# A change to a kernel

A Trainium2 kernel in Tile. Each change is traced through the code before it is run; then its result is given, and at the end why.

## The inputs

From the reference program:

~~~python
kernel_name = 'mk_gnn_preln_d1_gnn_r8_851e41'
_drawn_inputs = setup_inputs
def setup_inputs(seed: int=0):
    np.random.seed(seed)
    _w = jnp.asarray
    def _rec_inputs():
        import jax
        import jax.numpy as jnp
        _gk = jax.random.key(seed)
        x = -0.000202 + 1 * jax.random.normal(jax.random.fold_in(_gk, 1), (12500, 128), jnp.float32)
        src = jax.random.randint(jax.random.fold_in(_gk, 2), (200000,), 0, 12500, jnp.int32)
        dst = jnp.minimum((12500 * jax.random.uniform(jax.random.fold_in(_gk, 3), (200000,)) ** 2.0).astype(jnp.int32), 99999)
        _o = jnp.argsort(dst, stable=True)
        src = src[_o]
        dst = dst[_o]
        edge_attr_64 = 0.000155561 + 1.00019 * jax.random.normal(jax.random.fold_in(_gk, 11), (200000, 64), jnp.float32)
        return (x, src, dst, edge_attr_64)
    x, src, dst, edge_attr_64 = _rec_inputs()
    def _L0_gnn_setup():
        import jax, jax.numpy as jnp
        import numpy as np
        N_NODES, N_EDGES = (6250, 75000)
        NODE_DIM, EDGE_DIM = (128, 64)
        H, HD = (4, 32)
        key = jax.random.key(seed)
        k = jax.random.split(key, 6)
        node_features = jax.random.normal(k[0], (N_NODES, NODE_DIM), jnp.float32)
        edge_indices = jax.random.randint(k[1], (2, N_EDGES), 0, N_NODES, jnp.int32)
        edge_features = jax.random.normal(k[2], (N_EDGES, EDGE_DIM), jnp.float32)
        W_node = jax.random.normal(k[3], (H * HD, NODE_DIM), jnp.float32) / np.sqrt(NODE_DIM).astype(np.float32)
        W_edge = jax.random.normal(k[4], (H * HD, EDGE_DIM), jnp.float32) / np.sqrt(EDGE_DIM).astype(np.float32)
        a = jax.random.normal(k[5], (H, 3 * HD), jnp.float32)
        return {'node_features': node_features, 'edge_indices': edge_indices, 'edge_features': edge_features, 'W_node': W_node, 'W_edge': W_edge, 'a': a}
    _L0_gnn_all = _L0_gnn_setup()
    _L0_gnn_in = {k: v for k, v in _L0_gnn_all.items() if k in ('W_node', 'W_edge', 'a')}
    del _L0_gnn_all
    return {'x': x, 'src': src, 'dst': dst, 'edge_attr_64': edge_attr_64, 'L0_gnn_W_node': _L0_gnn_in['W_node'], 'L0_gnn_W_edge': _L0_gnn_in['W_edge'], 'L0_gnn_a': _L0_gnn_in['a']}
def setup_inputs(seed=0):
    import zlib
    import numpy as np
    out = dict(_drawn_inputs(seed))
    spreads = {}
    factors = {}
    for name, (base, spread) in spreads.items():
        noise = np.random.default_rng([zlib.crc32(name.encode()), seed]).standard_normal(out[name].shape)
        drawn = base * np.exp(spread * noise) if base else spread * noise
        out[name] = jnp.asarray(drawn.astype(out[name].dtype))
    for name, factor in factors.items():
        out[name] = (out[name] * factor).astype(out[name].dtype)
    return out
~~~

## The kernel

This version passes the check below. Parts that the changes do not touch are left out, as marked.

~~~python
# ... lines 1 to 4 stand in the diff
from concourse.masks import make_identity
from concourse._compat import with_exitstack
F32 = mybir.dt.float32
BF16 = mybir.dt.bfloat16
I32 = mybir.dt.int32
AF = mybir.ActivationFunctionType
OP = mybir.AluOpType
AX = mybir.AxisListType
P = 128
H, HD = 4, 32
HW = HD + 1
D = H * HD
# ... lines 17 to 19 left out
R_CNT, R_SRC, ROW = H * HW, H * HW + 1, H * HW + 5
J = 4
GE = J * P
NE = GE - 1
WIDE, NARROW = 112, 80
QG = 4
SBG = 16
PIECES = 3
SIDE = PIECES * H
NODE_T = 9
AT_ONCE = 4
RAW, MORE = 4, 2
QUADS = 8
ROWS_FROM, ROWS_AHEAD, ROW_BUFS = 6, 7, 3
# ... lines 34 to 40 stand in the diff
    return [(i, min(step, total - i)) for i in range(0, total, step)]
def class_of(q):
    return next(c[1:] for c in CLASSES if c[0] is None or q < c[0])
def node_windows(G):
    return [(q, g0 + i, k) for q, (g0, m) in enumerate(blocks(G, QG))
            for i, k in blocks(m, class_of(q)[0])]
@with_exitstack
def kernel_body(
    ctx: ExitStack,
    tc: tile.TileContext,
# ... lines 51 to 65 left out
):
# ... lines 67 to 69 left out
    G = dst_rows.shape[0]
    assert x.shape[0] >= max(NP, N + PARTS * WIDE) and x.shape[1] == D == P
    assert PARTS * WIDE >= QG * NARROW
    consts = ctx.enter_context(tc.tile_pool(name="consts", bufs=1))
    dram = ctx.enter_context(tc.tile_pool(name="dram", bufs=1, space=bass.MemoryType.DRAM))
    table = dram.tile([NP, ROW], F32, name="table")
    side = dram.tile([NP, SIDE], BF16, name="side")
    ident = consts.tile([P, P], F32, name="ident")
    make_identity(nc, ident)
# ... lines 79 to 83 left out
    lane = consts.tile([P, WIDE], F32, name="lane")
    nc.gpsimd.iota(lane, pattern=[[1, WIDE]], base=0, channel_multiplier=0,
                   allow_small_or_imprecise_dtypes=True)
    ones = consts.tile([P, P], F32, name="ones")
    nc.vector.memset(ones, 1.0)
    srci = consts.tile([P, G, J], I32, name="srci")
    slot = consts.tile([P, G, J], F32, name="slot")
    all_windows = node_windows(G)
    W = len(all_windows)
    windows_in = {}
    for w, (q, _, _) in enumerate(all_windows):
# ... lines 95 to 102 left out
    quads = blocks(G, QG)
    nq = len(quads)
    first_fold = nq - FOLDS
    g_fold = quads[first_fold][0]
    assert class_of(first_fold) == (1, NARROW)
    raw = RAW
# ... lines 109 to 111 left out
    ga_all = consts.tile([P, QUADS, QG, J, ROW], F32, name="ga")
    GA, GATHERED = {}, set()
# ... lines 114 to 124 left out
    def gather(q, rows, width, lo, hi):
        g0, m = quads[q]
        ga = GA[q] = ga_all[:, q % QUADS]
# ... lines 128 to 140 left out
    def together(*steps):
        steps = list(steps)
        while steps:
            steps = [st for st in steps if next(st, steps) is not steps]
    by_tile = lambda d, t0, T: d.rearrange("(p t) c -> p t c", p=P)[:, t0:t0 + T, :]
    with tc.manual_schedule():
        nc.sync.dma_start(srci[:, :g_raw], src_by_edge[:, :g_raw])
        GATHERED.update(range(raw))
        early = [(q, i) for q in range(raw + 1) for i in range(raws(q))]
        for _ in range(AT_ONCE):
# ... lines 151 to 224 left out
        def converted(q, psum, turn_pool, copy):
            ga = GA[q]
# ... lines 227 to 255 left out
        raw_pool = ctx.enter_context(tc.tile_pool(name="raw", bufs=2))
        load = ctx.enter_context(tc.tile_pool(name="load", bufs=3))
        EA, DB, PW = {}, {}, {}
# ... lines 259 to 261 left out
        def fetch_features(q):
            g0, m = quads[q]
            ea = EA[q] = load.tile([P, QG, 2, P], F32, name="ea")
            nc.sync.dma_start(ea[:, :m], edge_t[:, g0:g0 + m])
        def fetch_targets(q):
            g0, m = quads[q]
# ... lines 268 to 273 left out
        ) as node_ps, tc.tile_pool(name="index", bufs=1) as index, tc.tile_pool(
            name="index_ps", bufs=1, space=bass.MemoryType.PSUM
        ) as index_ps:
# ... lines 277 to 318 left out
            ends = [3, 6]
# ... lines 320 to 332 left out
            def node_scaled(b):
                if b < len(sets):
                    HN[b] = node.tile([P, NODE_T, D], F32, name="hn", bufs=2)
                    yield from scaled(HN[b], XT.pop(b), sets[b][1], *MV.pop(b))
            waiting = []
            def turn_nodes(b, t1, m, row):
                hT_ps = node_ps.tile([P, 512], F32, name="hT_ps")
                hT_ps = hT_ps[:, 0:3 * P].rearrange("p (t e) -> p t e", e=P)
                for t in range(m):
                    nc.tensor.transpose(hT_ps[:, t, :], HN[b][:, t1 + t, :], ident)
                hT = node.tile([P, 3, P], F32, name="hT")
                nc.vector.tensor_copy(hT[:, :m, :], hT_ps[:, :m, :])
                waiting.append((b, t1, m, hT, row))
            def node_values():
                b, t1, m, hT, row = waiting.pop(0)
# ... lines 348 to 360 left out
            def pieces():
                tp = node.tile([P, NT, PIECES, H], BF16, name="tp", bufs=1)
                for k in range(PIECES):
                    nc.vector.tensor_copy(tp[:, :, k, :], tgt)
                    if k < PIECES - 1:
# ... lines 366 to 370 left out
            together(node_statistics(0))
            together(node_statistics(1), node_scaled(0))
            index_steps = indexed()
            norm_raw = several(1, raw_statistics(raw_pool, 0), raw_scaled(0))
            step, steps = 0, sum(-(-T // 3) for T in sizes) - 9
            for b, (t0, T) in enumerate(sets):
                load_nodes(b + 4)
                if b >= len(sets) - 3 and b - len(sets) + 3 < min(2, nq):
# ... lines 379 to 383 left out
                for t1, m in blocks(T, 3):
# ... lines 385 to 387 left out
                    next(later, None)
                    next(soon, None)
                    while n_early - len(early) < min(step * n_early // steps + 1, n_early):
                        gather_early()
                    step += 1
                    if 4 <= b < 8:
                        next(index_steps, None)
                    if b >= len(sets) - 5:
                        next(norm_raw, None)
                together(later, soon)
            assert not early
            node_values()
            pieces()
# ... lines 401 to 407 stand in the diff
        q0 = sum(supers[-1]) if supers else 0
# ... lines 409 to 414 stand in the diff
        XW, LG, AT, U, DR = {}, {}, {}, {}, {}
        const_ps = ps.tile([P, 512], F32, name="const_ps")
        lane_ps, node_ps = const_ps[:, 0:WIDE], const_ps[:, WIDE:WIDE + W]
        share_ps, *sums_ps = [
            const_ps[:, at:at + n * QG * H].rearrange("p (g j h) -> p g j h", g=QG, h=H)
            for at, n in ((WIDE + W, 1), (512 - 2 * QG * J * H, J), (512 - QG * J * H, J))]
        share_ps = share_ps[:, :, 0, :]
        assert WIDE + W + QG * H + 2 * QG * J * H <= 512
        nc.vector.tensor_copy(lane_ps, lane)
        nc.vector.tensor_copy(node_ps, node_at)
        tops = consts.tile([1, H, len(supers) + 1], F32, name="tops")
        nc.vector.memset(tops, 0.0)
        def groups(s):
            q0, m = supers[s]
            g0 = quads[q0][0]
            return g0, quads[q0 + m - 1][0] + quads[q0 + m - 1][1] - g0
        U8 = mybir.dt.uint8
        def windows(of, size, w, n, engine=mybir.EngineType.SP):
# ... lines 433 to 438 left out
        due = {"weights": [], "inputs": [], "results": []}
        def issue(*kinds, all_of=False):
            for kind in kinds:
                for _ in range(len(due[kind]) if all_of else min(1, len(due[kind]))):
                    nc.sync.dma_start(*due[kind].pop(0))
        def fetch_windows(q):
            w, n = windows_in[q]
            span = class_of(q)[1]
            pw = PW[q] = load.tile([P, QG, SIDE], BF16, name="pw")
            at = windows(base_side, 2 * SIDE, w, n)
            due["weights"] += [(as_bytes(pw[:span, i, :]), rows_at(side, at[i], 2 * SIDE, span))
                               for i in range(n)]
        ROWS = {}
        inputs = work.tile([P, 4, QG, D], F32, name="inputs", bufs=1)
        nc.vector.memset(inputs[0:1], 0.0)
        nodes_at = lambda d, at: rows_at(d, at, 4 * D, PARTS * WIDE).rearrange(
            "(b p) c -> p b c", p=WIDE)
        def fetch_inputs(q):
            w, n = windows_in[q]
            span = class_of(q)[1]
            xw = XW[q] = inputs[:, q % 4]
            if q >= first_fold:
                at = ROWS[q] = windows(base_row, 4 * D, w, 1)
                due["inputs"].append((as_bytes(xw[1:1 + WIDE, 0:PARTS, :]), nodes_at(x, at[0])))
                return
            at = ROWS[q] = windows(base_row, 4 * D, w, n)
            due["inputs"] += [(as_bytes(xw[1:1 + span, i, :]), rows_at(x, at[i], 4 * D, span))
                              for i in range(n)]
        def fetch(q):
# ... lines 468 to 470 left out
            if q not in GATHERED:
                GATHERED.add(q)
                gather(q, table, ROW, raws(q), quads[q][1])
        def fetch_rows(s):
            g0, m = groups(s)
            dr = DR[s] = turned.tile([SBG * H, NE + 2], I32, name="dr", bufs=2)
            nc.sync.dma_start(dr[0:H * m, :],
                              dst_rows[g0:g0 + m, :].unsqueeze(0).to_broadcast([H, m, NE + 2]))
        def open_logits(q):
            if q == supers[of_quad[q]][0]:
                fetch_rows(of_quad[q])
            if q + 2 < nq:
                fetch(q + 2)
            AT[q] = work.tile([P, QG, GE], BF16, name="at")
            LG[q] = ps.tile([P, QG, J, PIECES, H], F32, name="lg")
        def logits(q, i):
            g0, m = quads[q]
            if i >= m:
                return
            ea, db, at, lg = EA[q], DB[q], AT[q], LG[q]
            k, span = class_of(q)
            w0 = windows_in[q][0]
            sw = PW[q][:span, i // k, :]
            nc.vector.tensor_tensor(
                at[:span, i, :],
                node_ps[:span, w0 + i // k:w0 + i // k + 1].to_broadcast([span, GE]),
                db[:span, i, :], op=OP.is_equal)
            for w in range(2):
                for j in (2 * w, 2 * w + 1):
                    nc.tensor.matmul(lg[:, i, j].rearrange("p k h -> p (k h)"),
                                     at[:span, i, j * P:(j + 1) * P], sw,
                                     start=i + j == 0, stop=False, skip_group_check=True)
                nc.tensor.matmul(lg[:, i, 2 * w:2 * w + 2, 0, :], ea[:, i, w, :], wblk,
                                 start=False, stop=True, skip_group_check=True)
        ST = {}
        def add_pieces(q):
            if q not in ST:
                m = quads[q][1]
# ... lines 509 to 511 left out
        def add_sources(q):
            s = of_quad[q]
            g0, m = quads[q]
            s0, sm = groups(s)
            if s not in U:
                U[s] = turned.tile([P, J, SBG * H], F32, name="U", bufs=2)
            u = U[s][:, :, 0:sm * H].rearrange("p j (h g) -> p g j h", h=H)[:, g0 - s0:g0 - s0 + m]
            add_pieces(q)
            nc.vector.tensor_tensor(u, ST.pop(q)[:, :m], GA[q][:, :m, :, R_SRC:R_SRC + H], op=OP.add)
            for kept in (EA, DB, PW, AT, LG):
                del kept[q]
        class acc_pool:
            @staticmethod
# ... lines 525 to 535 stand in the diff
            dr = DR.pop(s)
            earlier = dr[:R, 0:NE + 1]
            if 0 < s < len(supers) - 1:
                before_ps = ps.tile([P, GE], F32, name="t_ps")
                nc.scalar.copy(before_ps[:R], earlier)
                earlier = before_ps[:R]
            kp = KP[s] = turned.tile([SBG * H, GE + 1], F32, name="kp")
            nc.vector.tensor_tensor(kp[:R, 1:GE + 1], dr[:R, 1:NE + 2], earlier,
                                    op=OP.is_equal)
        def softmax(s):
            g0, m = groups(s)
            R = m * H
            kp = KP.pop(s)
            same, same_next = kp[:R, 1:GE], kp[:R, 2:GE + 1]
            if s == len(supers) - 1:
                add_pieces(state["logits"])
                yield
            flush()
            u = U.pop(s)
            t_ps = ps.tile([P, GE], F32, name="t_ps")
            for j in range(J):
                nc.tensor.transpose(t_ps[:R, j * P:(j + 1) * P], u[:, j, :R], ident)
            low = turned.tile([P, NE], F32, name="low")
# ... lines 559 to 562 left out
            run = turned.tile([SBG * H, GE], F32, name="run")
            nc.vector.memset(run[:R, 0:1], 0.0)
            run_e = run[:R, 1:GE]
            final = s == len(supers) - 1
            if not final:
                nc.scalar.copy(low[:R], att)
            yield
            raw = run_e if final else att
            nc.vector.tensor_tensor_scan(raw, same, att, initial=0.0, op0=OP.mult, op1=OP.max)
            nc.vector.tensor_tensor_scan(raw[:, ::-1], same_next[:, ::-1], raw[:, ::-1],
                                         initial=0.0, op0=OP.mult, op1=OP.max)
            if final:
                nc.scalar.copy(low[:R], att)
            two = turned.tile([SBG * H, 2], F32, name="two")
            for k, at in enumerate((GE - 1, 1)):
                nc.vector.tensor_copy(two[:R, k:k + 1], raw[:, at - 1:at])
            ex_ps = ps.tile([P, 2 * J * SBG * H], F32, name="ex_ps", bufs=2)
            other = ex_ps[:, J * SBG * H:]
            row_ps = other[0:1, 0:2 * R].rearrange("o (k h g) -> o k h g", k=2, h=H)
            for k in range(2):
                nc.tensor.matmul(other[0:1, k * R:(k + 1) * R], two[:R, k:k + 1], ident[:R, :R],
                                 start=True, stop=True)
            yield
            ends = turned.tile([1, 2, H, SBG + 1], F32, name="ends")
            nc.vector.tensor_copy(ends[:, 0, :, 0], tops[:, :, s])
            nc.vector.memset(ends[:, 1, :, m], 0.0)
            for h in range(H):
                nc.vector.tensor_tensor_scan(ends[:, 0, h, 1:m + 1], thru[:, g0:g0 + m],
                                             row_ps[:, 0, h, :], initial=tops[:, h, s:s + 1],
                                             op0=OP.mult, op1=OP.max)
                nc.vector.tensor_tensor_scan(
                    ends[:, 1, h, 0:m][:, ::-1], thru_back[:, g0:g0 + m][:, ::-1],
                    row_ps[:, 1, h, :][:, ::-1], initial=0.0, op0=OP.mult, op1=OP.max)
            nc.vector.tensor_copy(tops[:, :, s + 1], ends[:, 0, :, m])
            into = turned.tile([1, 2, SBG * H], F32, name="into")
            for k in range(2):
                nc.vector.tensor_copy(into[:, k, :R].rearrange("o (h g) -> o h g", h=H),
                                      ends[:, k, :, k:k + m])
            fac = turned.tile([1, H], F32, name="fac", bufs=2)
            nc.vector.tensor_tensor(fac, ends[:, 0, :, 0], ends[:, 1, :, 0], op=OP.max)
            nc.vector.tensor_tensor(fac, ends[:, 0, :, 0], fac, op=OP.subtract)
            nc.scalar.activation(fac, fac, AF.Exp)
            col_ps = other[0:R, 2 * R:2 * R + 2]
# ... lines 606 to 613 stand in the diff
            nc.vector.tensor_tensor_scan(att, same, raw, initial=col[:R, 0:1], op0=OP.mult,
                                         op1=OP.max)
            top = att
            nc.vector.tensor_tensor_scan(top[:, ::-1], same_next[:, ::-1], att[:, ::-1],
                                         initial=col[:R, 1:2], op0=OP.mult, op1=OP.max)
            ex = turned.tile([SBG * H, GE], F32, name="ex")
            nc.vector.memset(ex[:R, 0:1], 0.0)
            nc.vector.tensor_tensor(ex[:R, 1:GE], low[:R], top, op=OP.subtract)
            nc.scalar.activation(ex[:R, 1:GE], ex[:R, 1:GE], AF.Exp)
            nc.vector.scalar_tensor_tensor(run_e, same_next, 0.0, top,
                                           op0=OP.is_equal, op1=OP.mult)
            yield
            for j in range(J):
                nc.tensor.transpose(ex_ps[:, j * SBG * H:j * SBG * H + R], ex[:R, j * P:(j + 1) * P],
                                    ident[:R, :R])
            other = acc_pool.tile([P, 512], F32, name="acc")
# ... lines 630 to 638 stand in the diff
            nc.vector.memset(xs[:, :, 0:m], 1.0)
            nc.scalar.copy(xs[:, :, m:m + R], top_ps)
            XS[s] = ex_ps[:, 0:J * SBG * H].rearrange("p (j r) -> p j r", j=J), xs, fac
            yield
        ROW_TILES = {}
        def loaded_by_row(engine, kind, a_quad, j):
            chunks = [(q, i) for q, i, c in by_row if c == j]
            arrived = [tc.alloc_semaphore(f"rows_{j}_{b}") for b in range(ROW_BUFS)]
            def sources_of(q, i):
                e = (quads[q][0] + i) * GE + j * P
# ... lines 649 to 653 left out
            for k, (q, i) in enumerate(chunks):
                at_row = work.tile([1, P], I32, name=f"at_row{j}")
                nc.vector.tensor_scalar(at_row, of, float(4 * ROW), None, op0=OP.mult)
                to = work.tile([P, ROW], F32, name=f"by_row{j}", bufs=ROW_BUFS)
                for p in range(P):
# ... lines 659 to 666 left out
                    tc.add_to_no_dep_group(f"rows{q}_{i}_{j}", row.ins)
# ... lines 668 to 670 left out
        def load_rows(steps, q, n):
            for _ in range(n if q >= (ROWS_FROM if steps is by_scalar else SYNC_FROM) else 0):
                next(steps, None)
        def take_rows(q):
            for i, j in [at[1:] for at in by_row if at[0] == q]:
                to, arrived, count = ROW_TILES.pop((q, i, j))
                nc.scalar.wait_ge(arrived, count)
                taken = nc.scalar.copy(GA[q][:, i, j, :], to)
                tc.declare_no_dep(taken.ins, group=f"rows{q}_{i}_{j}",
                                  reason="a semaphore counts the rows of this chunk")
                tc.declare_fence(taken.ins, group=f"rows{q}_{i}_{j}")
        by_scalar = loaded_by_row(nc.scalar, mybir.EngineType.Activation, *scalar_rows)
        next(by_scalar)
        by_sync = loaded_by_row(nc.sync, mybir.EngineType.SP, *sync_rows)
        next(by_sync)
# ... lines 686 to 697 stand in the diff
        def carried_in(q, i, ga, fc):
            if not quads[q][0] + i:
                return
            before = state["before"]
            into = ga[0:1, i, 0, 0:R_CNT + 1]
            if fc is None:
                nc.scalar.copy(into, before[0:1, 0:R_CNT + 1])
            else:
                nc.vector.tensor_tensor(
                    into[:, 0:H * HW].rearrange("p (h w) -> p h w", w=HW),
                    before[0:1, 0:H * HW].rearrange("p (h w) -> p h w", w=HW),
                    fc.unsqueeze(2).to_broadcast([1, H, HW]), op=OP.mult)
                nc.scalar.copy(into[:, R_CNT:], before[0:1, R_CNT:R_CNT + 1])
        def complete_window(q, i, ga, hot, pt, acc, fc):
            carry(q, i, ga, hot, acc, fc, True)
            load_rows(by_scalar, q, BEHIND_COUNT + BEHIND_SUMS)
            summed(q, i, pt, acc, None)
        def summed(q, i, pt, acc, bank):
            k, span = class_of(q)
            state["before"] = acc
            if k > 1:
                den = work.tile([P, H], F32, name="den_of")
                nc.scalar.activation(den[:1 + span], acc[:, R_SRC:R_SRC + H], AF.Exp, scale=-1.0)
                divisions.append((q, None, den, i // k, bank))
                return
            nc.scalar.copy(pt[:1 + span, i, :], acc)
            parts = (2,) if first_fold - 2 <= q < first_fold else ()
            if i + 1 in parts or i == windows_in[q][1] - 1:
                lo = max([at for at in parts if at <= i], default=0)
                den = work.tile([P, QG, H], F32, name="den")
                nc.scalar.activation(den[:1 + span, lo:i + 1, :],
                                     pt[:1 + span, lo:i + 1, R_SRC:R_SRC + H], AF.Exp, scale=-1.0)
                divisions.append((q, pt, den, lo, i + 1))
        HOT, RES = {}, {}
        hot_all = work.tile([P, 3, QG, J, 1 + WIDE], F32, name="hot", bufs=1)
        def marks(q):
# ... lines 734 to 745 stand in the diff
                val, val, weight.unsqueeze(3).to_broadcast([P, J, H, HW]), op=OP.mult)
# ... lines 747 to 756 stand in the diff
            s0, sm = groups(s)
            ga = GA.pop(q)
            heads = lambda t: t[:, :, 0:sm * H].rearrange("p j (h g) -> p j h g", h=H)
# ... lines 760 to 781 stand in the diff
                    acc = bank[0:1 + span, 0:ROW]
                    fc = fac if g == s0 else None
                carried = new and g > 0
                for j in range(1 if carried else 0, J):
                    nc.tensor.matmul(acc, hot[:, i, j, 0:1 + span], ga[:, i, j, :],
                                     start=new and j == (1 if carried else 0), stop=i % k > 1 and i % k == k - 1 and j == J - 1)
                complete(new)
                if k == 1:
                    begun.append((q, i, ga, hot, pt, acc, fc))
                if i % k == 1:
                    carry(q, i - 1, ga, hot, acc, fc, k == 2)
                if i == m - 1:
# ... lines 794 to 800 stand in the diff
                yield
        SHIFT = {}
        for a in range(first_fold, nq):
            SHIFT[a] = ga_all[:, (a + 2) % QUADS].rearrange("p g j r -> p (g j r)")[
                :, 0:QG * PARTS * (1 + WIDE)].rearrange("p (g b c) -> p g b c", b=PARTS, c=1 + WIDE)
        rel = consts.tile([P, FOLDS, QG, PARTS], F32, name="rel")
        least = consts.tile([P, 1], F32, name="least")
        def relative():
            nc.vector.scalar_tensor_tensor(least, ident[:, 0:1], -float(PAD), part,
                                           op0=OP.mult, op1=OP.add)
            for q in range(first_fold, nq):
                w, n = windows_in[q]
                to = rel[:, q - first_fold, :n]
                nc.vector.tensor_tensor(to[:, :, 0], node_at[:, w:w + n],
                                        node_at[:, w:w + 1].to_broadcast([P, n]), op=OP.subtract)
                for b in range(PARTS)[::-1]:
                    nc.vector.tensor_scalar(to[:, :, b], to[:, :, 0], least, -1.0 - b * WIDE,
                                            op0=OP.add, op1=OP.add)
                yield
        def shifts(q, i):
            to = SHIFT[q][:1 + NARROW, i]
            R = 1 + NARROW
            nc.vector.memset(to[:, :, 0:1], 0.0)
            nc.vector.tensor_copy(to[:, 0, 0:1], ident[:R, 0:1])
            nc.vector.tensor_tensor(
                to[:, :, 1:1 + WIDE], lane_ps[:R].unsqueeze(1).to_broadcast([R, PARTS, WIDE]),
                rel[:R, q - first_fold, i].unsqueeze(2).to_broadcast([R, PARTS, WIDE]),
                op=OP.is_equal)
        def folded():
            s = len(supers) - 1
            s0, sm = groups(s)
            ex, xs, fac = XS[s]
            heads = lambda t: t[:, :, 0:sm * H].rearrange("p j (h g) -> p j h g", h=H)
            beside = xs[:, :, 0:sm * (H + 1)].rearrange("p j (h g) -> p g j h", g=sm)
            order = [(q, i) for q in range(first_fold, nq) for i in range(quads[q][1])]
            rows = {q: GA.pop(q) for q in range(first_fold, nq)}
# ... lines 837 to 844 stand in the diff
                    carried_in(first_fold, 0, rows[first_fold], fac if g_fold == s0 else None)
            while divisions:
                divide(*divisions.pop(0))
            banks, accs, pts = {}, {}, {}
            def chunks(q, i):
                bank = ps.tile([P, 512], F32, name="acc", bufs=3)
                accs[q, i] = bank[0:1 + NARROW, 0:ROW]
                for j in range(0 if i else 1, J):
                    nc.tensor.matmul(accs[q, i], HOT[q][:, i, j, 0:1 + NARROW], rows[q][:, i, j, :],
                                     start=j == (0 if i else 1), stop=i > 0 and j == J - 1)
            def copied(q, i):
                if q not in pts:
                    pts[q] = work.tile([P, QG, ROW], F32, name="pt", bufs=3)
                nc.scalar.copy(pts[q][:1 + NARROW, i], accs.pop((q, i)))
            def fold(q, i, last):
                new = q not in banks
# ... lines 861 to 867 stand in the diff
            def shares(q):
                acc = banks[q][0:1 + WIDE, 0:PARTS * ROW].rearrange("p (b r) -> p b r", r=ROW)
                state["before"] = banks[q]
                den = work.tile([P, QG, H], F32, name="den")[:1 + WIDE, 0:PARTS]
                nc.scalar.activation(den, acc[:, :, R_SRC:R_SRC + H], AF.Exp, scale=-1.0)
                return q, acc, den
            def finish(q, acc, den):
                R = 1 + WIDE
                val = acc[:, :, 0:H * HW].rearrange("p b (h w) -> p b h w", w=HW)
                nc.vector.scalar_tensor_tensor(
                    den, acc[:, :, R_CNT:R_CNT + 1].to_broadcast([R, PARTS, H]), float(E), den,
# ... lines 879 to 882 left out
                res = work.tile([P, QG, D], F32, name="res")[:R, 0:PARTS]
                nc.vector.tensor_tensor(
                    res.rearrange("p b (h d) -> p b h d", d=HD), val[:, :, :, 0:HD],
                    den.unsqueeze(3).to_broadcast([R, PARTS, H, HD]), op=OP.mult)
                nc.vector.tensor_tensor(res, res, XW[q][:R, 0:PARTS], op=OP.add)
                due["results"].append((nodes_at(out, ROWS[q][0]), as_bytes(res[1:R])))
                issue("results", all_of=True)
            waits = []
            for q in range(first_fold, nq):
                g0, m = quads[q]
                for i in range(m):
                    chunks(q, i)
                    if i == min(1, m - 1):
                        if q > first_fold:
                            carried_in(q, 0, rows[q], fac if g0 == s0 else None)
                        nc.tensor.matmul(accs[q, 0], HOT[q][:, 0, 0, 0:1 + NARROW], rows[q][:, 0, 0, :],
# ... lines 899 to 911 left out
            finish(*shares(nq - 1))
        def divide_range(q, den, at, acc):
            issue("results", all_of=True)
            span = class_of(q)[1]
            R = 1 + span
# ... lines 917 to 919 left out
            nc.vector.scalar_tensor_tensor(
                den, acc[:, R_CNT:R_CNT + 1].to_broadcast([R, H]), float(E), den,
# ... lines 922 to 925 left out
            nc.vector.tensor_tensor(
                product.rearrange("p (h d) -> p h d", d=HD), val[:, :, 0:HD],
                den.unsqueeze(2).to_broadcast([R, H, HD]), op=OP.mult)
            if not at:
                RES[q] = work.tile([P, QG, D], F32, name="res")
            res = RES[q][:R, at]
            nc.vector.tensor_tensor(res, product, XW[q][:R, at], op=OP.add)
            due["results"].append((rows_at(out, ROWS[q][at], 4 * D, span), as_bytes(res[1:R])))
        def divide(q, pt, den, lo, hi):
            if pt is None:
                return divide_range(q, den, lo, hi)
            issue("results", *(["inputs"] if q == first_fold - 1 else []), all_of=True)
            span = class_of(q)[1]
            n, R = hi - lo, 1 + span
            xw = XW[q][:R, lo:hi]
            pt = pt[:R, lo:hi]
            den = den[:R, lo:hi]
            val = pt[:, :, 0:H * HW].rearrange("p g (h w) -> p g h w", w=HW)
            nc.vector.scalar_tensor_tensor(
                den, pt[:, :, R_CNT:R_CNT + 1].to_broadcast([R, n, H]), float(E), den,
                op0=OP.subtract, op1=OP.mult)
            nc.vector.scalar_tensor_tensor(den, den, -1.0, val[:, :, :, HD],
                                           op0=OP.mult, op1=OP.add)
            nc.vector.reciprocal(share_ps[0:R, :n, :], den)
            if not lo:
                RES[q] = work.tile([P, QG, D], F32, name="res")
            res = RES[q][:R, lo:hi]
            nc.vector.tensor_tensor(
                res[:, :n, :].rearrange("p g (h d) -> p g h d", d=HD), val[:, :, :, 0:HD],
                share_ps[0:R, :n, :].unsqueeze(3).to_broadcast([R, n, H, HD]), op=OP.mult)
            nc.vector.tensor_tensor(res[:, :n, :], res[:, :n, :], xw, op=OP.add)
            due["results"] += [(rows_at(out, ROWS[q][lo + i], 4 * D, span),
                                as_bytes(res[1:R, i, :])) for i in range(n)]
            if q >= first_fold - 2:
                issue("results", all_of=True)
        def all_logits(q):
            flush()
            open_logits(q)
            take_rows(q)
            for i in range(QG):
                logits(q, i)
                if i == 0 and q == sum(supers[of_quad[q]]) - 1:
                    keeps(of_quad[q])
                issue("weights")
                if i == QG - 1 and q + 2 < nq:
                    issue("weights", all_of=True)
                    fetch_targets(q + 2)
                load_rows(by_sync, q, BEHIND_LOGITS)
                yield
            state["logits"] = q
        def flush():
            if "logits" in state:
                add_sources(state.pop("logits"))
        def late(q, copy=nc.scalar.copy):
            return [converted(q, acc_pool, work, copy)]
        def continued():
            carried = turned.tile([SBG * H, GE], F32, name="run")[0:1, 0:G]
            nc.vector.memset(carried, 0.0)
            begin = 0
            for k in sorted({c[1] for c in CLASSES}, reverse=True):
                until = max(g + n for q, g, n in all_windows
                            if class_of(q)[0] == k and q < first_fold)
                nc.vector.tensor_copy(carried[:, begin:until:k], cont[:, begin:until:k])
                begin = until
            nc.vector.tensor_copy(carried[:, g_fold:G:QG], cont[:, g_fold:G:QG])
            yield
            nc.vector.tensor_scalar(slot[0:1, :, 0], carried, -1.0, None, op0=OP.add)
# ... lines 993 to 998 left out
        def normed(q):
            return several(2, raw_statistics(raw_pool, q), raw_scaled(q))
        def checked():
            yield from relative()
            bad = turned.tile([1, 2, W], F32, name="bad")
# ... lines 1004 to 1011 left out
            for at, _, span in CLASSES:
                until = next((w for w in range(W) if at is not None and all_windows[w][0] >= at), W)
                for k, most in enumerate((span - 1, span)):
# ... lines 1015 to 1018 left out
            fell = turned.tile([P, -(-G // P)], F32, name="fell")
            nc.vector.memset(fell, 0.0)
            for k, (g0, n) in enumerate(blocks(G, P)):
                rows = turned.tile([P, NE + 1], I32, name="rows")
                nc.scalar.dma_start(rows[:n], dst_rows[g0:g0 + n, 0:NE + 1])
                yield
                falls = turned.tile([P, NE], F32, name="low")
# ... lines 1026 to 1031 left out
            nc.tensor.matmul(fell_ps, ones[:, 0:1], fell, start=True, stop=True)
            worst = turned.tile([1, 3], F32, name="worst")
# ... lines 1034 to 1041 left out
        with tc.manual_schedule():
            for q in range(min(2, nq)):
                fetch(q)
                issue("weights", all_of=True)
            on_vector = nc.vector.tensor_copy
            assert supers[0] == (0, 2) and supers[1] == (2, 2)
            held = [(q, i) for q in range(raw, min(QUADS, nq)) for i in range(raws(q), quads[q][1])]
            GATHERED.update(range(raw, QUADS))
            def some(*numbers):
                for n in numbers:
                    for _ in range(min(n, len(held))):
                        held_gather(*held.pop(0), table, ROW)
                    yield
            together(some(2, 0, 1, 0, 1), *late(0, on_vector), normed(1),
                     continued())
            together(some(1, 0, 1, 0, 1), *late(1, on_vector), all_logits(0), normed(2))
            together(some(0, 0, 1), all_logits(1), raw_statistics(raw_pool, 3))
            check_steps = checked()
            for s, (q0, m) in enumerate(supers):
                ahead = list(range(q0 + m, sum(supers[s + 1]))) if s + 1 < len(supers) else []
# ... lines 1062 to 1090 stand in the diff
                    together(check_steps)
                if s < 2:
                    complete()
                for a in ahead:
                    together(all_logits(a))
                if not s:
                    together(*late(3))
            folded()
    with tc.If(redo > 0):
        tile_any_order(tc, x[0:NP], src, dst, edge_t, table, side, wblk, ident, part, out[0:NP], by_tile,
                       E)
@with_exitstack
def tile_any_order(ctx, tc, x, src, dst, edge_t, table, side, wblk, ident, part, out, by_tile, E):
# ... lines 1104 to 1106 left out
    pool = ctx.enter_context(tc.tile_pool(name="any", bufs=1))
    psum = ctx.enter_context(tc.tile_pool(name="any_ps", bufs=1, space=bass.MemoryType.PSUM))
    dram = ctx.enter_context(tc.tile_pool(name="any_dram", bufs=1, space=bass.MemoryType.DRAM))
# ... lines 1110 to 1126 left out
    with tc.For_i(0, EP // (2 * P), 1) as pair:
        eT = pool.tile([P, 1, P], F32, name="any_eT")
        nc.sync.dma_start(eT, pairs[:, bass.ds(pair, 1), :])
        lg = psum.tile([P, 2, H], F32, name="any_lg")
        nc.tensor.matmul(lg, eT[:, 0, :], wblk, start=True, stop=True)
        for c in range(2):
# ... lines 1133 to 1139 left out
            ga = pool.tile([P, ROW], F32, name="any_ga")
            tg = pool.tile([P, SIDE], BF16, name="any_tg")
            st = pool.tile([P, ROW], F32, name="any_st")
            for o, i, ix in ((ga, table, si), (tg, side, di),
# ... lines 1144 to 1148 left out
            nc.tensor.transpose(dT, dfl.to_broadcast([P, P]), ident)
            same = pool.tile([P, P], F32, name="any_same")
            nc.vector.tensor_tensor(same, dT, dfl.to_broadcast([P, P]), op=OP.is_equal)
            att = pool.tile([P, H], F32, name="any_att")
            nc.vector.tensor_tensor(att, lg[:, c, :], ga[:, R_SRC:R_SRC + H], op=OP.add)
            for k in range(PIECES):
# ... lines 1155 to 1166 left out
            ex = pool.tile([P, 2, H], F32, name="any_ex")
# ... lines 1168 to 1174 left out
            sums = psum.tile([P, ROW], F32, name="any_sums")
# ... lines 1176 to 1212 left out
def laid_out(x, src, dst, edge, w_node, w_edge, a):
    import numpy as np
    N, E = x.shape[0], src.shape[0]
    G = -(-E // NE)
# ... lines 1217 to 1225 left out
    before = np.concatenate([minus, places[:-1, -1]])
    after = np.concatenate([places[1:, 1], minus])
    ends = np.stack([places[:, 1], np.concatenate([places[:-1, -1], dst[-1:]])])
    at = np.array([(g, g + k - 1) for _, g, k in node_windows(G)])
# ... lines 1230 to 1232 left out
    for g0, m in blocks(G, QG)[-FOLDS:]:
        of_group[1, g0:g0 + m] = ends[1, g0 + m - 1]
    ends = np.concatenate([ends.ravel(), of_group.ravel(), of_window.ravel()])
# ... lines 1236 to 1255 left out
def kernel(**inputs):
# ... lines 1257 to 1263 left out
    for name, v in laid_out(*[_np.asarray(inputs[n]) for n in _INS]).items():
        v = _np.ascontiguousarray(v)
        arrays[f"in_{name}_dram"] = v
        args.append(nc.dram_tensor(f"in_{name}_dram", v.shape, _mybir.dt.from_np(v.dtype), kind="ExternalInput").ap())
    N, E = inputs["x"].shape[0], inputs["src"].shape[0]
    args.append(nc.dram_tensor("out_0_dram", arrays["in_x_dram"].shape, _mybir.dt.float32, kind="ExternalOutput").ap())
# ... lines 1270 to 1273 left out
~~~

## The check

Each version is built for the chip and then run in the instruction-level simulator with its race detector on. The run must end, and the outputs must be finite and agree with the reference within bounds. A version can fail by a data race, a semaphore race, a deadlock, NaN or inf, wrong values, a read of memory that it has not written, or a refusal by the build. The simulator fills memory that was never written with NaN and refuses most reads of bytes that still belong to an earlier tile. Tile gives a tile its slot at its first write; tiles of one tag take their slots in the order in which the code first writes them, while other ready work may be reordered; a deadlock over slots is found when the kernel is built.

## Change 1, to the kernel above

~~~diff
--- before.py
+++ after.py
@@ -1,4 +1,5 @@
 from contextlib import ExitStack
+from itertools import chain
 import concourse.bass as bass
 import concourse.tile as tile
 from concourse import mybir
@@ -34,7 +35,7 @@
 BEHIND_COUNT, BEHIND_SUMS, BEHIND_QUAD = 5, 1, 4
 SYNC_FROM, BEHIND_LOGITS, BEHIND_HOT = 2, 3, 2
 CLASSES = (22, 4, NARROW), (36, 4, WIDE), (75, 2, WIDE), (None, 1, NARROW)
-FOLDS, PARTS, FREE = 2, 3, 3
+FOLDS, PARTS = 1, 3
 SETS = max(NODE_T, QG * J)
 PAD = 1 << 20
 def blocks(total, step):
@@ -401,7 +402,7 @@
             together(index_steps)
             together(norm_raw)
     per = SBG // QG
-    ends = [2, 2], [3, 3, 2, 2, 2, 2]
+    ends = [2, 2, 3], [3, 3, 2, 2, 1]
     amid = max(nq - sum(ends[0]) - sum(ends[1]), 0)
     supers = []
     for m in ends[0] + [n for _, n in blocks(amid, per)] + ends[1]:
@@ -409,6 +410,7 @@
         supers += [(q0, min(m, nq - q0))] if q0 < nq else []
     of_quad = {q: s for s, (q0, m) in enumerate(supers) for q in range(q0, q0 + m)}
     assert sorted(of_quad) == list(range(nq))
+    assert [m for _, m in supers[-3:]] == [2, 2, FOLDS] and quads[-1][1] == QG
     with tc.tile_pool(name="work", bufs=2) as work, \
             tc.tile_pool(name="turned", bufs=1) as turned, \
             tc.tile_pool(name="ps", bufs=1, space=bass.MemoryType.PSUM) as ps:
@@ -525,11 +527,6 @@
             def tile(shape, dtype, name):
                 return ps.tile(shape, dtype, name=name, bufs=3)
         XS, XE = {}, {}
-        def run_on(n):
-            unread = ps.tile([P, QG, J, PIECES, H], F32, name="lg")
-            unread = unread.rearrange("p i j k h -> p (i j k h)")[:, 0:P]
-            for _ in range(n):
-                nc.tensor.matmul(unread, ident, ones, start=True, stop=True)
         KP = {}
         def keeps(s):
             R = groups(s)[1] * H
@@ -606,8 +603,6 @@
             for k in range(2):
                 nc.tensor.matmul(col_ps[:, k:k + 1], into[:, k, :R], ones[0:1, 0:1],
                                  start=True, stop=True)
-            if s == len(supers) - 1:
-                run_on(12)
             yield
             col = turned.tile([SBG * H, 2], F32, name="col")
             nc.vector.tensor_copy(col[:R], col_ps)
@@ -630,9 +625,8 @@
             top_ps = other[:, 512 - J * SBG * H:].rearrange("p (j r) -> p j r", j=J)[:, :, 0:R]
             for j in range(J):
                 nc.tensor.transpose(top_ps[:, j, :], run[:R, j * P:(j + 1) * P], ident[:R, :R])
-            if final:
-                run_on(2)
-                XE[s] = turned.tile([P, J, SBG * H], F32, name="xe")
+            if s >= len(supers) - 2:
+                XE[s] = turned.tile([P, J, SBG * H], F32, name="xe", bufs=2)
                 nc.scalar.copy(XE[s][:, :, 0:R],
                                ex_ps[:, 0:J * SBG * H].rearrange("p (j r) -> p j r", j=J)[:, :, 0:R])
             xs = turned.tile([P, J, SBG * (H + 1)], F32, name="xs", bufs=2)
@@ -686,12 +680,14 @@
         begun, divisions = [], []
         state = {}
         def complete(window=True):
-            division = divisions.pop(0) if divisions else None
+            division = divisions.pop(0) if divisions and "hold" not in state else None
             if begun and window:
                 complete_window(*begun.pop())
             if division:
                 divide(*division)
         def carry(q, i, ga, hot, acc, fc, stop):
+            if not quads[q][0] + i:
+                return
             carried_in(q, i, ga, fc)
             nc.tensor.matmul(acc, hot[:, i, 0, 0:acc.shape[0]], ga[:, i, 0, :], start=False,
                              stop=stop)
@@ -734,12 +730,24 @@
             g0, m = quads[q]
             hot = hot_all[:, q % 3]
             nc.scalar.copy(hot[:, :m, :, 0], is_last[:, g0:g0 + m, :])
-            if q >= first_fold - 1:
-                for i in range(0 if q >= first_fold else 1, m):
-                    for j in range(J):
-                        nc.gpsimd.tensor_scalar(hot[:, i, j, 1:1 + NARROW], lane[:, 0:NARROW],
-                                                slot[:, g0 + i, j:j + 1], None, op0=OP.is_equal)
             return hot
+        def mark(q, i, hot):
+            span = class_of(q)[1]
+            nc.vector.tensor_tensor(
+                hot[:, i, :, 1:1 + span],
+                lane_ps[:, 0:span].unsqueeze(1).to_broadcast([P, J, span]),
+                slot[:, quads[q][0] + i, :].unsqueeze(2).to_broadcast([P, J, span]), op=OP.is_equal)
+        def marked():
+            complete()
+            for q in range(first_fold - 2, nq):
+                hot = marks(q)
+                for i in range(quads[q][1]):
+                    mark(q, i, hot)
+                    yield
+                    if divisions:
+                        divide(*divisions.pop(0))
+                        yield
+                HOT[q] = hot
         def weighed(engine, ga, i, weight):
             val = ga[:, i, :, 0:H * HW].rearrange("p j (h w) -> p j h w", w=HW)
             engine.tensor_tensor(
@@ -747,10 +755,9 @@
         def sums(q):
             for a in range(q + 1 if q else 0, min(q + 2, first_fold)):
                 fetch_inputs(a)
-            if q == first_fold - 1:
+            if q == first_fold - 2:
                 for a in range(first_fold, nq):
                     fetch_inputs(a)
-            if q == first_fold - 2:
                 issue("inputs", all_of=True)
             g0, m = quads[q]
             s = of_quad[q]
@@ -760,22 +767,19 @@
             ex, xs, fac = XS[s]
             k, span = class_of(q)
             pt = work.tile([P, QG, ROW], F32, name="pt", bufs=3) if k == 1 else None
-            hot = HOT.pop(q) if q in HOT else marks(q)
+            early = q in HOT
+            hot = HOT.pop(q) if early else marks(q)
             beside = xs[:, :, 0:sm * (H + 1)].rearrange("p j (h g) -> p g j h", g=sm)
             nc.scalar.copy(ga[:, :m, :, R_CNT:R_SRC + H], beside[:, g0 - s0:g0 - s0 + m])
             for i in range(m):
                 g = g0 + i
-                if q == first_fold - 1 and i == 1:
-                    for a in range(first_fold, nq):
-                        HOT[a] = marks(a)
                 if first_fold - 4 <= q < first_fold - 4 + FOLDS:
                     shifts(q + 4, i)
-                weighed(nc.vector, ga, i, heads(ex)[:, :, :, g - s0])
-                if q < first_fold - 1 or not i:
-                    nc.vector.tensor_tensor(
-                        hot[:, i, :, 1:1 + span],
-                        lane_ps[:, 0:span].unsqueeze(1).to_broadcast([P, J, span]),
-                        slot[:, g, :].unsqueeze(2).to_broadcast([P, J, span]), op=OP.is_equal)
+                on_gpsimd = early and (q, i) > (first_fold - 2, 1)
+                weighed(nc.gpsimd if on_gpsimd else nc.vector, ga, i,
+                        heads(XE[s] if on_gpsimd else ex)[:, :, :, g - s0])
+                if not early:
+                    mark(q, i, hot)
                 new = i % k == 0
                 if new:
                     bank = ps.tile([P, 512], F32, name="acc", bufs=3)
@@ -794,7 +798,7 @@
                     load_rows(by_scalar, q + 1, BEHIND_QUAD)
                 if k > 1 and i % k == k - 1:
                     summed(q, i, pt, acc, bank)
-                issue("inputs", "results", *(["inputs"] * 3 if q == first_fold - 1 else []))
+                issue("inputs", "results")
                 if k > 1:
                     load_rows(by_scalar, q, BEHIND_COUNT + BEHIND_SUMS)
                 load_rows(by_sync, q, BEHIND_HOT)
@@ -837,8 +841,9 @@
             for q, ga in rows.items():
                 g0, m = quads[q]
                 nc.scalar.copy(ga[:, :m, :, R_CNT:R_SRC + H], beside[:, g0 - s0:g0 - s0 + m])
+            complete()
             for q, i in order:
-                on_gpsimd = q == nq - 1 and i < FREE
+                on_gpsimd = (q, i) == order[-1]
                 weighed(nc.gpsimd if on_gpsimd else nc.vector, rows[q], i,
                         heads(XE[s] if on_gpsimd else ex)[:, :, :, quads[q][0] + i - s0])
                 if (q, i) == order[min(1, len(order) - 1)]:
@@ -861,7 +866,7 @@
                 if new:
                     banks[q] = (ps.tile([P, 512], F32, name="t_ps") if q == nq - 1 else
                                 ps.tile([P, 512], F32, name="ex_ps", bufs=2))
-                for b in range(PARTS):
+                for b in range((i * NARROW + NARROW - 1) // WIDE + 1):
                     nc.tensor.matmul(banks[q][0:1 + WIDE, b * ROW:(b + 1) * ROW],
                                      SHIFT[q][:1 + NARROW, i, b], pts[q][:1 + NARROW, i],
                                      start=new and b == 0, stop=last, skip_group_check=True)
@@ -1062,29 +1067,42 @@
                 now, ahead = ahead[:1], ahead[1:]
                 beside = [sums(q0 - 1)] if s not in (0, 2) else [] if s else late(2) + [raw_scaled(3)]
                 beside += late(raw) if s == 1 else []
+                if s == len(supers) - 2:
+                    beside = [marked()]
                 turned_stage = softmax(s)
                 if s == len(supers) - 1:
+                    state["hold"] = True
+                    older = chain(sums(q0 - 2), sums(q0 - 1))
+                    next(older)
                     next(turned_stage)
                     next(turned_stage)
                     redo = nc.values_load(flag[0:1, 0:1], min_val=0, max_val=1)
-                    next(beside[0])
+                    next(older)
                     next(turned_stage)
+                    next(older)
                     next(turned_stage)
-                    next(beside[0])
+                    next(older)
                     next(turned_stage)
-                    next(beside[0])
+                    divide(*divisions.pop(0))
+                    next(older)
                     next(turned_stage)
+                    divide(*divisions.pop(0))
+                    next(older)
                     next(turned_stage)
-                    next(beside[0])
-                    complete()
-                    beside, turned_stage = [], iter(())
+                    beside, turned_stage = [older], iter(())
                 if not s:
                     beside.insert(0, some(1, 1, 1, 1, 1, len(held)))
-                together(*beside, *map(all_logits, now), turned_stage)
+                if s == len(supers) - 2:
+                    together(turned_stage, *map(all_logits, now), *beside)
+                else:
+                    together(*beside, *map(all_logits, now), turned_stage)
                 assert not held
-                for k in range(m if s == 1 else 0 if s == len(supers) - 1 else m - 1):
+                for k in range(m if s == 1 else 0 if s >= len(supers) - 2 else m - 1):
                     now, ahead = ahead[:1], ahead[1:]
-                    together(sums(q0 + k), *map(all_logits, now), *([] if s else [normed(raw)]))
+                    several_sums = [sums(q0 + k)]
+                    if s == len(supers) - 3:
+                        several_sums.append(sums(q0 + k + 1))
+                    together(chain(*several_sums), *map(all_logits, now), *([] if s else [normed(raw)]))
                     if s > 4:
                         next(check_steps, None)
                 if s == len(supers) - 2:
~~~

### Trace

1. The hunks, in the diff's order.
- `chain` is imported.
- `FOLDS` goes from 2 to 1, and `FREE` is dropped.
- `ends` becomes `[2, 2, 3], [3, 3, 2, 2, 1]`, and an assert on the last supers is added.
- `run_on` and its two calls go (PE matmuls into PSUM tag `lg`).
- `XE` is now written for the last two supers, with tag `xe` at two buffers.
- `complete` respects `"hold"`, and `carry` returns for group 0.
- `marks` loses its GpSimd loop. `mark` and `marked` fill `hot_all` on Vector.
- `sums` uses prefilled hots and puts some `weighed` calls on GpSimd.
- `folded` completes first, puts only the last group on GpSimd, and `fold` writes fewer parts.
- The super loop has a new order for its last three trips.

2. Sizes. E = 200000 and NE = 511 give G = 392 and nq = 98, and every quad has 4 groups. `ends` sums to 7 and 11, so `amid` is 80, or 20 supers of 4, and there are 28 supers. The tail is s=23: 87-89, s=24: 90-92, s=25: 93-94, s=26: 95-96, s=27: 97. The new assert sees [2, 2, 1] and 4, so it holds. `first_fold` is 97, of class (1, NARROW). W = 22+14+78+92 = 206, and 112+206+16+128 = 462 is at most 512.

3. `run_on` removed: were its writes read? Its tile is named `unread` and no printed line reads it. PSUM tags remain `const_ps` 1, `lg` 1, `t_ps` 1, `ex_ps` 2 and `acc` 3, which is 8 banks. In SBUF, `xe` grows by 4*64*4 = 1024 bytes while `rel` shrinks by 48, so the growth is small.

4. `XE[26]`: who writes it before the GpSimd read? Softmax(26) writes columns 0:R with R = 8*4 = 32, and `heads` takes `sm * H` = 32. It is in SBUF, and so is `ga`, which suits an engine that the Trainium skill's PSUM page bars from PSUM. `XE[27]` takes the second buffer.

5. `hot_all` slots: `marked` writes q%3 = 2, 0, 1 for 95, 96, 97. Slot 1 was last used by 94, whose pending carry on (94,3) is emitted by the `complete()` that opens `marked`. `mark` covers columns 1:81 for all four groups and `marks` covers column 0, so `hot[:, i, j, 0:1 + span]` is fully written.

6. Divisions under `"hold"`. `complete()` in `marked` adds (94, 0..4), which `marked` divides after its next mark. At s=27, the third `next(older)` completes (95,1) and appends 95's first half; the first explicit divide comes after the fourth. The fifth is `sums(96)`, i=0, which completes (95,3) and appends the second half before the second divide. No pop meets an empty list. `folded` calls `complete()` and then drains 96.

7. The printed yields of final softmax number six, while there are seven bare `next(turned_stage)`. The passing code has the same seven, so one yield lies in lines 559 to 562. `older` gives eight yields, and six are taken before the remainder.

8. `acc` banks at the tail. Before (95,0), only acc(94,3) is held. For (95,2), acc(94,3) has had its last read in the carry of (95,0). When softmax(27) takes its `acc`, (96,1) is open and (96,0) is the `before`, so one slot of three is free. No cycle here.

9. Inputs: `sums(95)` fetches 96 into slot 0 and 97 into slot 1, then issues all. Slot 1 last held 93, which was divided within `sums(94)`. Slot 2 (94) is read by the divide in `marked`.

10. `fold`: i = 0, 1, 2, 3 give 1, 2, 3, 3 parts. The first matmul, with start, clears the bank's bits, as the Trainium skill states in PSUM Partial Sum Buffer, so part 1's first write at i=1 overwrites. All three parts are written by i=3. Whether a window can begin more than 80 nodes after the last is guarded in lines left out.

11. `carry` for group 0: `carried` is False there, so j=0 is already summed, and skipping the second matmul removes a repeat. For k=4 the stop still falls at i=3.

12. `together(turned_stage, *map(all_logits, now), *beside)` at s=26 has `ahead` = [97], so `all_logits(97)` runs beside softmax(26). Flush order: softmax(26) goes first and its `flush()` adds 96's sources to `U[26]`. `lg` is read there before 97 takes it. That closes.

13. What else does `all_logits(97)` write in its first step? `if i == 0 and q == sum(supers[of_quad[q]]) - 1:` has sum((97, 1)) - 1 = 97, so `keeps(27)` runs before the first yield. It writes `kp = KP[s] = turned.tile([SBG * H, GE + 1], F32, name="kp")`. Pool `turned` has `bufs=1` and this line gives no other count, so tag `kp` has one slot.

14. Who holds that slot? `kp(26)` was written in `all_logits(96)` at s=25. Softmax(26) does `kp = KP.pop(s)` and builds `same` and `same_next` as views. Its first segment ends by the yield after `low`, before any scan. The readers come later: the two scans into `raw`, the two scans with `col`, and the `scalar_tensor_tensor` into `run_e`.

15. Order of emission on Vector: softmax(26) segment one, then `keeps(27)` writing `kp(27)`, then the scans reading `kp(26)`. The write of `kp(27)` needs the slot, the slot is free only after the scans, and the scans stand behind that write in the same queue. If the builder keeps the written order, nothing behind the waiting write can pass it.

16. Does the earlier shape have this? With supers of at least two quads, the last quad of the next super runs in the later `for k` loop, after softmax(s) has ended. s=25 in the new code still does so: 95 beside softmax(25), 96 in the loop. Only a super of one quad brings `keeps` into softmax's own interleave, and s=27 is the only one.

17. Could the builder move the scans ahead? They need nothing from `kp(27)`, so a free reordering could let them go first. The code stands inside `with tc.manual_schedule():`, whose name and hand-placed steps point to the written order. `dr` has two buffers and `keeps(27)` skips `t_ps`, so neither adds a second wait; `kp` alone is short.

18. The one serious finding is the single `kp` slot: the next tile's first write is placed ahead of the last reads of the current one. The other places close on their own lines. In the written order this is a cycle that the build should report before any value is computed; the doubt is only whether the scheduler may lift the scans over the write. The forecast is a deadlock over the `kp` slot.

Verdict before the run: it deadlocks (chance of passing: 34 in 100).

### Result

The version deadlocked.

~~~text
DeadlockException: Deadlock detected!
Tile kp_29502 (needed by I-29503, InstTensorTensor from kernel.py::540) is waiting for a slot of tag 'kp' (without tag= or offset=, a tile's tag is its name) of pool 'turned' (bufs=1); all of that tag's slots are held by kp_29346.
If the tiles on a line above must be live at the same time, raise bufs= for their tag or give some of them another tag.
  line 1288, in kernel: with _tile.TileContext(nc) as tc:
~~~

## Trying a fix

Steps 13 to 15 found it: kp_29502, needed by I-29503, is `kp(27)`; kp_29346, holding the slot of pool 'turned' (bufs=1), is `kp(26)`. The repair must write `kp(27)` after softmax(26)'s last scan; moving `keeps(27)` costs no SBUF, unlike a second buffer.

~~~diff
--- before.py
+++ after.py
@@ -543,4 +543,6 @@
             g0, m = groups(s)
             R = m * H
+            if s == len(supers) - 1:
+                keeps(s)
             kp = KP.pop(s)
             same, same_next = kp[:R, 1:GE], kp[:R, 2:GE + 1]
@@ -970,5 +972,5 @@
             for i in range(QG):
                 logits(q, i)
-                if i == 0 and q == sum(supers[of_quad[q]]) - 1:
+                if i == 0 and q == sum(supers[of_quad[q]]) - 1 and q < nq - 1:
                     keeps(of_quad[q])
                 issue("weights")
~~~

`keeps(27)` now opens softmax(27), after every read of `kp(26)` has been emitted, so one slot suffices. `DR[27]` is still filled in `open_logits(97)`, and the last super takes no `t_ps` there. No tile grows. The counts of `acc`, `den` and `pt` through the new tail also close. What remains is a fault that the deadlock hid, such as a race around the row loads in left-out lines or wrong values in the fold. Chance of passing: 71 in 100.

The patched version passed the check.

The run confirms that keeping `keeps(27)` out of `softmax(26)` cures the deadlock for the check; the patched version was not run on a chip. It gives up that one overlap, keeps the rest of change 1, and adds no buffer. The try's "must" binds this repair alone: the message also offers more buffers for the tag, which was not tried. The last read that the patch puts before the write is the `scalar_tensor_tensor` into `run_e`, which comes after the last scan and reads `same_next`, a view of `kp(26)`.

## Why change 1 failed

The deciding rule comes from the text of the check and from the message, with the written order: a tile takes its slot at its first write, and one slot cannot serve two live tiles. A write that waits for a slot cannot stand ahead of the reads that release it on the same Vector queue.

In the kernel before change 1 the last super had two quads, so its `keeps` ran in the `for k` loop after `softmax` had ended.

On a chip. The build stops while the instructions are being ordered, so no program exists and nothing reaches a chip.

The trace in hindsight. Steps 13 to 15 decided it, and they hold. Step 16 is right that supers of two or more quads escape, but their last quad does not always run in the `for k` loop: at s=2 of change 1, quad 10 is left to `for a in ahead`, which also comes after softmax(2) has ended.

Step 7 infers a seventh yield in left-out lines; the passing kernel's seven bare calls support it. Step 10 leaves a guard on window starts to left-out lines. Step 17 left open whether the builder might lift the scans over the write; the result settles that it did not. The trace named no second fault, and the patched version showed none in the check.

To carry over. When a regrouping changes how long a stage is, recheck which first writes now fall inside the previous stage's interleave, and compare the number of slots of each tag with its older tiles whose reads are still to be emitted.
